# A change to a kernel

A Trainium2 kernel in raw Bass. Each change is traced through the code before it is run; then its result is given, and at the end why.

## The inputs

From the reference program:

~~~python
kernel_name = 'mk_adj_preln_d2_adj_64_abb032'
_drawn_inputs = setup_inputs
def setup_inputs(seed: int = 0):
    np.random.seed(seed)
    _w = jnp.asarray
    def _rec_inputs():
        import jax
        import jax.numpy as jnp
        _gk = jax.random.key(seed)
        x = -0.006082 + 1.001 * jax.random.normal(jax.random.fold_in(_gk, 1), (8192, 64), jnp.float32)
        _a = jax.random.bernoulli(jax.random.fold_in(_gk, 2), 0.000976562, (8192, 8192))
        _a = jnp.logical_or(_a, jnp.swapaxes(_a, -1, -2))
        _a = jnp.logical_or(_a, jnp.eye(8192, dtype=bool))
        adj = _a.astype(jnp.int32)
        return x, adj
    x, adj = _rec_inputs()
    def _L0_gnn_setup():
        import jax, jax.numpy as jnp
        import numpy as np
        ALPHA = 0.2
        NEG_INF = -9000000000000000.0
        key = jax.random.key(seed)
        k1, k2, k3, k4 = jax.random.split(key, 4)
        N, F_IN, F_OUT = (1024, 64, 64)
        h = jax.random.normal(k1, (N, F_IN), dtype=jnp.float32)
        adj = jax.random.randint(k2, (N, N), 0, 2, dtype=jnp.int32)
        lim_W = 1.414 * np.sqrt(6.0 / (F_IN + F_OUT))
        W = jax.random.uniform(k3, (F_IN, F_OUT), minval=-lim_W, maxval=lim_W, dtype=jnp.float32)
        lim_a = 1.414 * np.sqrt(6.0 / (2 * F_OUT + 1))
        a = jax.random.uniform(k4, (2 * F_OUT, 1), minval=-lim_a, maxval=lim_a, dtype=jnp.float32)
        return {'h': h, 'adj': adj, 'W': W, 'a': a}
    _L0_gnn_all = _L0_gnn_setup()
    _L0_gnn_in = {k: v for k, v in _L0_gnn_all.items() if k in ('W', 'a', )}
    del _L0_gnn_all
    def _L1_gnn_setup():
        import jax, jax.numpy as jnp
        import numpy as np
        N = 8192
        F_IN = 64
        F_OUT = 64
        ALPHA = 0.2
        NEG_INF = -9000000000000000.0
        key = jax.random.key(seed)
        k1, k2, k3, k4 = jax.random.split(key, 4)
        h = jax.random.normal(k1, (N, F_IN), dtype=jnp.float32)
        adj = jax.random.randint(k2, (N, N), 0, 2, dtype=jnp.int32)
        W = jax.random.normal(k3, (F_OUT, F_IN), dtype=jnp.float32) * (1.0 / np.sqrt(F_IN))
        a = jax.random.normal(k4, (2 * F_OUT,), dtype=jnp.float32) * (1.0 / np.sqrt(2 * F_OUT))
        return {'h': h, 'adj': adj, 'W': W, 'a': a}
    _L1_gnn_all = _L1_gnn_setup()
    _L1_gnn_in = {k: v for k, v in _L1_gnn_all.items() if k in ('W', 'a', )}
    del _L1_gnn_all
    return {
        "x": x,
        "adj": adj,
        "L0_gnn_W": _L0_gnn_in["W"],
        "L0_gnn_a": _L0_gnn_in["a"],
        "L1_gnn_W": _L1_gnn_in["W"],
        "L1_gnn_a": _L1_gnn_in["a"],
    }
def setup_inputs(seed=0):
    import zlib
    import numpy as np
    out = dict(_drawn_inputs(seed))
    spreads = {}
    factors = {}
    for name, (base, spread) in spreads.items():
        noise = np.random.default_rng([zlib.crc32(name.encode()), seed]).standard_normal(out[name].shape)
        drawn = base * np.exp(spread * noise) if base else spread * noise
        out[name] = jnp.asarray(drawn.astype(out[name].dtype))
    for name, factor in factors.items():
        out[name] = (out[name] * factor).astype(out[name].dtype)
    return out
~~~

## The kernel

This version passes the check below. Parts that the changes do not touch are left out, as marked.

~~~python
from contextlib import ExitStack
import numpy as np
import concourse.bass as bass
from concourse import mybir
ALU = mybir.AluOpType
ACT = mybir.ActivationFunctionType
AX = mybir.AxisListType
F32 = mybir.dt.float32
BF16 = mybir.dt.bfloat16
FP16 = mybir.dt.float16
FP8 = mybir.dt.float8e4
I32 = mybir.dt.int32
U16 = mybir.dt.uint16
U8 = mybir.dt.uint8
P = 128
# ... lines 16 to 23 left out
SEED = 2.0 ** -80
FAR = 1e30
def gat2_kernel(nc, x, adj, w0, a0, w1, a1, out):
    N, F = x.shape
    TILES = N // P
    GT = 4
    GROUP = GT * P
    GROUPS = N // GROUP
    GTS = (4, 8)
    LGROUPS = tuple(TILES // gt for gt in GTS)
    CTS = (8, 4)
    CHUNKS = tuple(TILES // ct for ct in CTS)
# ... lines 36 to 43 left out
    STEPS = N // LW
    GSTEPS = GT * STEPS
    PACE = GSTEPS // CHUNKS[0]
    AHEAD = 6 * PACE
# ... lines 48 to 50 left out
    H = F + 1
    PARTS = 2
    PIECE = PARTS * H
    COLS = (0, PIECE, 2 * PIECE, 3 * PIECE)
    TOP = 2.0 ** 14
    QT = TILES // 4
    QB = QT // GT
    SB = 8
    SPLITS = TILES // SB
    TOG = 4
    EARLY = 3
    SPANS = (((0, 4),), ((0, EARLY), (EARLY, 4)))
    TURN = (0, 4)
    PROJ = (2, 6)
    ALL = 2 * GSTEPS
    FINISH = 6
    assert GSTEPS == 2 * GROUPS and NAT == 8 and AHEAD == 24 and STAGES == 8
    assert all(c % TOG == 0 and u == CPU * ct and BLOCK == ct * gt * P
               for c, u, ct, gt in zip(CHUNKS, UTS, CTS, GTS))
    def steps_at(c, limit):
        return [s for s in range(AHEAD + c * PACE, AHEAD + (c + 1) * PACE) if s < limit]
    def words_at(c, limit):
        done = [s + 1 for s in range(AHEAD + (c - 2) * PACE, AHEAD + (c - 1) * PACE) if (s + 1) % STEPS == 0]
# ... lines 74 to 87 stand in the diff
    def chunk(L, g, c):
        return g * CHUNKS[L] + (LAYER[L] + c)
    def where(L, r, e, side):
        if L == 0:
# ... lines 92 to 98 left out
    with ExitStack() as ctx:
        def sb(name, shape, dt):
            return ctx.enter_context(nc.sbuf_tensor(name, shape, dt))
        def sem(name):
            return ctx.enter_context(nc.semaphore(name))
        x1 = nc.dram_tensor("x1_scratch", (N, F), F32)
        s_dram = nc.dram_tensor("s_scratch", (2, N), F32)
        d_dram = nc.dram_tensor("d_scratch", (2, N), F32)
        y_general = nc.dram_tensor("y_general", (2, N, F), F32)
        psum = ctx.enter_context(nc.psum_tensor("psum", [P, 8, 512], F32))
        words = sb("words", [P, TILES, N // BITS], U16)
# ... lines 110 to 127 left out
        ident = sb("ident", [P, P], F32)
        pack_w = sb("pack_w", [P, WPT], BF16)
        ones_w = sb("ones_w", [P, P], BF16)
        seed_w = sb("seed_w", [P, COLS[3]], BF16)
        seed = sb("seed", [P, H], F32)
        seed_part = sb("seed_part", [P, H], BF16)
        seed_sum = sb("seed_sum", [P, H], F32)
# ... lines 135 to 139 left out
        mean = sb("mean", [P, TILES], F32)
        var = sb("var", [P, TILES], F32)
# ... lines 142 to 178 left out
        xall = (toggle[:, 0:4 * TILES * F].bitcast(F32).rearrange("p (t f) -> p t f", t=TILES),
# ... lines 180 to 187 left out
        square = ([work_f[:, q * QT * F:(q + 1) * QT * F].rearrange("p (t f) -> p t f", t=QT) for q in range(4)],
# ... lines 189 to 217 left out
        apart = sem("apart")
        const_pe = sem("const_pe")
        x_in = [sem(f"x_in{q}") for q in range(4)]
        chain = sem("chain")
# ... lines 222 to 228 stand in the diff
        ht_ready = sem("ht_ready")
        wh_mm = sem("wh_mm")
        s_turn = sem("s_turn")
        s_copied = sem("s_copied")
# ... lines 233 to 240 left out
        whmean_mm = sem("whmean_mm")
        seed_step = sem("seed_step")
        seed_ready = sem("seed_ready")
# ... lines 244 to 286 left out
        def when_unsafe(eng, L, body):
            eng.wait_ge(unsafe_ready, L + 1)
            flag_value = eng.value_load(unsafe[0:1, L:L + 1], min_val=0, max_val=2)
            with eng.If(flag_value > 0):
                body()
        def settled(eng):
            eng.sem_inc(apart, 1)
# ... lines 294 to 298 left out
        def _(sp):
            sp.dma_start(wrow[:, 0, :], w0).then_inc(const_in, 16)
            sp.dma_start(wrow[:, 1, :], w1).then_inc(const_in, 16)
            for k in range(2):
                sp.dma_start(acol[:, 0, k:k + 1], a0[k * F:(k + 1) * F, :]).then_inc(const_in, 16)
                sp.dma_start(acol[:, 1, k:k + 1], a1[k * F:(k + 1) * F].unsqueeze(1)).then_inc(const_in, 16)
            def load_x(L, q0, q1):
                src = src_of[L].rearrange("(t p) f -> p t f", p=P)
                for q in range(q0, q1):
                    sp.dma_start(xall[L][:, q * QT:(q + 1) * QT, :], src[:, q * QT:(q + 1) * QT, :]).then_inc(x_in[q], 16)
# ... lines 309 to 326 left out
            def load_row(L, g):
# ... lines 328 to 332 left out
                sp.dma_start(into[:, g % 2, :] if isinstance(g, int) else into[:, bass.ds(g % 2, 1), :].rearrange("p o i -> p (o i)"),
                             s_dram[L:L + 1, bass.ds(g * rows, rows)].to_broadcast((P, rows))).then_inc(row_in, 16)
            def general(L):
                sp.wait_ge(gen_d_copied[L], 1)
                sp.dma_start(d_dram[L].rearrange("(t p) -> t p", p=P), d_turned).then_inc(gen_d_stored[L], 16)
                sp.wait_ge(gen_d_stored[L], 16)
                with sp.Fori(0, TILES) as r:
                    sp.dma_start(x_gen, src_of[L].rearrange("(t p) f -> t p f", p=P)[bass.ds(r, 1)]
                                 .rearrange("t p f -> (t p) f")).then_inc(gen_x_in[L], 16)
                    for c in range(LC):
                        sp.wait_ge(gen_masked[L], r * LC + (c + 1))
                        settled(sp)
                        sp.dma_start(adj_chunk, adj_t[bass.ds(r, 1), :, c, :].rearrange("r p w -> (r p) w")
                                     ).then_inc(gen_in[L], 16)
                        sp.dma_start(d_row, d_dram[L:L + 1, c * LW:(c + 1) * LW].to_broadcast((P, LW))
                                     ).then_inc(gen_in[L], 16)
                    sp.wait_ge(gen_y[L], r + 1)
                    settled(sp)
                    sp.dma_start(y_general[L].rearrange("(t p) f -> t p f", p=P)[bass.ds(r, 1)]
                                 .rearrange("t p f -> (t p) f"), y_gen).then_inc(gen_y_stored[L], 16)
                    sp.wait_ge(gen_y_stored[L], (r + 1) * 16)
                    settled(sp)
# ... lines 355 to 365 left out
            with sp.Fori(2, GROUPS) as g:
                sp.wait_ge(masks_ready, (g - 1) * CHUNKS[0])
# ... lines 368 to 370 left out
            sp.wait_ge(conv, GROUPS * GSTEPS + STAGES)
# ... lines 372 to 375 left out
            when_unsafe(sp, 0, lambda: replace(0, EARLY, 4, 2))
            load_x(1, EARLY, 4)
            store_s(1)
            when_unsafe(sp, 1, lambda: general(1))
            load_row(1, 0)
            load_row(1, 1)
            with sp.Fori(2, LGROUPS[1]) as g:
                sp.wait_ge(masks_ready, (g - 1) * CHUNKS[1] + LAYER[1])
# ... lines 384 to 388 left out
            when_unsafe(sp, 1, lambda: replace(1, 0, 4, 1))
        @block.scalar
        def _(act):
            act.sem_inc(stored, 2)
            act.sem_inc(bank_free, GT)
            def store_words(g, k):
                r = g * GT + k
                act.wait_ge(packed, (r + 1) * STEPS + NAT)
                settled(act)
# ... lines 398 to 412 stand in the diff
                for b in range(b0, b1):
                    act.wait_ge(turned, L * GROUPS + b + 1)
                    nc.scalar.activation(ht[:, b % 2, :], psum[:, TURN[L] + b % 2, 0:2 * P], ACT.Relu
                                         ).then_inc(ht_ready, 1)
                    if L == 0 and b % 8 == 7:
                        store_words(0, b // 8)
            def prepare(L):
                act.wait_ge(s_turn, L + 1)
                nc.scalar.copy(s_turned, psum[0:TILES, TURN[L], 0:P]).then_inc(s_copied, 1)
                act.wait_ge(exp_in, L + 1)
                nc.scalar.activation(dg[:, 0, :], sd[:, :, 1], ACT.Exp, bias=shift[:, 0:1])
# ... lines 424 to 429 stand in the diff
                            act.wait_ge(scaled[e], i * 2 + (L * SPLITS + k + 1))
                            settled(act)
                            nc.scalar.copy(parts[e][:, bass.ds((i * 2 + k) * SB, SB), 0, 0:F],
                                           rest[:, e, k, :, :]).then_inc(hi_ready[e], 1)
                if L == 0:
                    store_words(0, 2)
                    for i in range(SPLITS // 2):
# ... lines 437 to 439 left out
                else:
                    with act.Fori(0, SPLITS // 2) as i:
                        round_off(i)
            def general(L):
                act.wait_ge(gen_d_turn[L], 1)
                nc.scalar.copy(d_turned, psum[0:TILES, TURN[L] + 1, 0:P]).then_inc(gen_d_copied[L], 1)
                with act.Fori(0, TILES) as r:
                    for c in range(LC):
                        act.wait_ge(gen_scores[L], r * LC + (c + 1))
                        settled(act)
                        nc.scalar.activation(scores[c], scores[c], ACT.Exp, bias=minus_max).then_inc(gen_probs[L], 1)
                    for c in range(LC):
                        act.wait_ge(gen_turned[L], r * LC + (c + 1))
                        act.wait_ge(gen_mm[L], r * LC + (c + 1))
                        settled(act)
                        nc.scalar.copy(probs_t, psum[:, 0:2, :].rearrange("p b (t i) -> p (b t) i", i=P)
                                       ).then_inc(gen_lhs[L], 1)
                    act.wait_ge(gen_neg[L], r + 1)
                    settled(act)
                    nc.scalar.activation(th0[:, 0, :], hneg0[:, 0, :], ACT.Tanh, scale=0.5).then_inc(gen_tanh[L], 1)
                act.wait_ge(gen_y[L], TILES)
# ... lines 461 to 471 left out
            def take_sums(L, g, side):
                gt = GTS[L]
                act.wait_ge(sums_free, g + (L * LGROUPS[0] + 1))
                for r in range(gt):
# ... lines 476 to 478 left out
                    else:
                        act.wait_ge(chunk_used, chunk(L, g, CHUNKS[L] - 1) + (TOG + 1))
# ... lines 481 to 492 left out
            def group(L, g, limit, first, side=0):
                act.wait_ge(row_in, (g + (L * LGROUPS[0] + 1)) * 16)
                for c in range(CHUNKS[L]):
# ... lines 496 to 499 left out
                    if not first:
                        if L == 0 and c == 1:
                            take_sums(0, g - 1, 0)
                        if L == 0 and c == 5:
                            tanh(0, g - 1)
                        if L == 1 and c == 2:
                            take_sums(1, g - 1, 1 - side)
# ... lines 507 to 529 stand in the diff
                group(1, h * 2 + 2, 0, False, 0)
            group(1, LGROUPS[1] - 1, 0, False, 1)
            take_sums(1, LGROUPS[1] - 1, 1)
            tanh(1, LGROUPS[1] - 1)
        @block.gpsimd
        def _(pool):
            nc.gpsimd.memset(ident[:, :], 0.0).then_inc(const_pool, 1)
            pool.wait_ge(const_pool, 1)
            nc.gpsimd.affine_select(out=ident[:, :], in_=ident[:, :], compare_op=ALU.not_equal, fill=1.0, base=0,
# ... lines 539 to 549 left out
            pool.wait_ge(x_in[2], 16)
# ... lines 551 to 559 left out
        def _(dve):
            dve.sem_inc(conv, STAGES)
            dve.sem_inc(wh_free, 2)
            dve.sem_inc(parts_ready[0], 2)
            dve.sem_inc(parts_ready[1], 2)
            dve.sem_inc(sums_free, 1)
            links = [0]
            def link(ins):
                links[0] += 1
                ins.then_inc(chain, 1)
                dve.wait_ge(chain, links[0])
            def constants():
# ... lines 572 to 574 left out
                nc.vector.memset(seed[:, F:H], SEED)
                nc.vector.memset(seed_w[:, :], 0.0).then_inc(const_dve, 1)
# ... lines 577 to 582 left out
                link(nc.vector.tensor_tensor(hot, ident[:, :], power, ALU.mult))
                link(nc.vector.tensor_reduce(packing_sum, hot.rearrange("p (b w e) -> p w b e", b=8, w=WPT), AX.XY,
                                             ALU.add))
                nc.vector.tensor_copy(pack_w[:, :], packing_sum).then_inc(const_dve, 1)
                dve.wait_ge(const_pe, 1)
                nc.vector.tensor_copy(wcol[:, :, :], psum[0:F, 0, 0:2 * F].rearrange("p (l f) -> p l f", l=2)
                                      ).then_inc(const_dve, 1)
                dve.wait_ge(const_pe, 2)
                nc.vector.tensor_copy(waug[0:F, :, 0, F:F + 2], psum[0:F, 1, 0:4].rearrange("p (l k) -> p l k", l=2))
                nc.vector.tensor_copy(waug[0:F, 0, 0, 0:F], wrow[:, 0, :])
                nc.vector.tensor_copy(waug[0:F, 1, 0, 0:F], wcol[:, 1, :]).then_inc(const_dve, 1)
            def convert(eights, s):
                dve.wait_ge(stage_in[s % STAGES], (eights + (s // STAGES + 1)) * 16)
# ... lines 596 to 626 stand in the diff
                dve.wait_ge(std_ready, L + span + 1)
                link(nc.vector.reciprocal(rstd[:, t], std[:, t]))
                link(nc.vector.tensor_tensor(newton[:, t], rstd[:, t], rstd[:, t], ALU.mult))
                link(nc.vector.tensor_tensor(newton[:, t], newton[:, t], var[:, t], ALU.mult))
                link(nc.vector.tensor_scalar(newton[:, t], newton[:, t], -0.5, 1.5, ALU.mult, ALU.add))
                link(nc.vector.tensor_tensor(rstd[:, t], rstd[:, t], newton[:, t], ALU.mult))
            def take_wh(L, i):
                for k in range(QB):
                    b = i * QB + k
                    if L == 0:
                        convert(0, 4 + b)
                    dve.wait_ge(wh_mm, b + (L * GROUPS + 1))
                    got = psum[:, PROJ[L] + k % 2, 0:GT * (F + 2)].rearrange("p (t f) -> p t f", t=GT)
                    t = bass.ds(b * GT, GT)
                    nc.vector.tensor_tensor(wh[:, t, :], got[:, :, 0:F],
                                            rstd[:, t].unsqueeze(2).to_broadcast((P, GT, F)), ALU.mult)
                    nc.vector.tensor_tensor(sd[:, t, :], got[:, :, F:F + 2],
                                            rstd[:, t].unsqueeze(2).to_broadcast((P, GT, 2)),
                                            ALU.mult).then_inc(wh_free, 1)
                    dve.wait_ge(wh_free, b + (L * GROUPS + 3))
                    ins = nc.vector.tensor_reduce(block_top[:, bass.ds(b, 1)], wh[:, t, :], AX.XY, ALU.max,
                                                  apply_absolute_value=True)
                ins.then_inc(tops_found, 1)
            def prepare(L):
                dve.wait_ge(wh_free, 2 + (L + 1) * GROUPS)
                dve.wait_ge(tops_found, (L + 1) * 4)
                link(nc.vector.tensor_scalar(minus_d[:, :], sd[:, :, 1], -1.0, None, ALU.mult))
                nc.vector.tensor_reduce(tops[:, 0:1], sd[:, :, 1], AX.X, ALU.max)
                nc.vector.tensor_reduce(tops[:, 2:3], minus_d[:, :], AX.X, ALU.max)
                nc.vector.tensor_reduce(tops[:, 1:2], block_top[:, :], AX.X, ALU.max).then_inc(dmax_part, 1)
                if L == 0:
                    for s in range(20, 28):
                        convert(0, s)
                nc.vector.tensor_scalar(steep_d[:, :], sd[:, :, 1], STEEP, None, ALU.mult)
                dve.wait_ge(dmax_ready, L + 1)
                nc.vector.tensor_scalar(shift[:, 0:1], top[:, 0:1], -1.0, None, ALU.mult)
                nc.vector.tensor_scalar(shift[:, 1:2], top[:, 0:1], -LEAK, None, ALU.mult)
                link(nc.vector.tensor_scalar(shift[:, 3:4], top[:, 1:2], 1.0, 1.0 / TOP, ALU.max, ALU.mult))
                nc.vector.reciprocal(shift[:, 2:3], shift[:, 3:4])
                link(nc.vector.tensor_tensor(beyond[:, 0:1], top[:, 0:1], top[:, 2:3], ALU.add))
                nc.vector.tensor_scalar(beyond[:, 0:1], beyond[:, 0:1], SPREAD, None, ALU.is_gt)
                link(nc.vector.tensor_scalar(beyond[:, 1:2], top[:, 1:2], TALL, None, ALU.is_gt))
                nc.vector.tensor_tensor(unsafe[:, L:L + 1], beyond[:, 0:1], beyond[:, 1:2], ALU.add
                                        ).then_inc(unsafe_ready, 1)
                link(nc.vector.tensor_scalar(zc[:, 0, :], sd[:, :, 0], top[:, 0:1], None, ALU.add))
                link(nc.vector.tensor_scalar(zc[:, 1, :], zc[:, 0, :], LEAK, None, ALU.mult))
# ... lines 673 to 678 stand in the diff
                dve.sem_inc(factors, 1)
                for e in range(2):
                    ins = nc.vector.tensor_copy(parts[e][:, :, 0, F], dg[:, e, :])
                link(ins)
                for e in range(2):
                    nc.vector.tensor_tensor(parts[e][:, :, 1, F], dg[:, e, :], parts[e][:, :, 0, F], ALU.subtract)
                def split(i):
                    for e in range(2):
                        dve.wait_ge(parts_ready[e], i * 2 + (L * SPLITS + 2))
                    for k in range(2):
                        t = bass.ds((i * 2 + k) * SB, SB)
                        for e in range(2):
                            nc.vector.tensor_tensor(rest[:, e, k, :, :], wh[:, t, :],
                                                    dg[:, e, t].unsqueeze(2).to_broadcast((P, SB, F)),
                                                    ALU.mult).then_inc(scaled[e], 1)
                    if L == 0:
                        for s in range(28 + 7 * i, 35 + 7 * i):
                            convert(0, s)
                    for k in range(2):
                        t = bass.ds((i * 2 + k) * SB, SB)
                        for e in range(2):
# ... lines 700 to 738 stand in the diff
                with dve.Fori(0, TILES) as r:
                    done = [0]
                    def link(ins):
                        done[0] += 1
                        ins.then_inc(gen_step[L], 1)
                        dve.wait_ge(gen_step[L], r * GEN_STEPS + done[0])
                    for c in range(LC):
                        dve.wait_ge(gen_in[L], r * (LC * 32) + (c + 1) * 32)
                        link(nc.vector.tensor_scalar(scores[c], adj_chunk, 0, None, ALU.is_gt))
                        link(nc.vector.tensor_tensor(masked_d, scores[c], d_row, ALU.mult))
                        link(nc.vector.tensor_scalar(scores[c], scores[c], FAR, -FAR, ALU.mult, ALU.add))
                        link(nc.vector.tensor_tensor(scores[c], scores[c], masked_d, ALU.add))
                        dve.sem_inc(gen_masked[L], 1)
                        link(nc.vector.tensor_reduce(chunk_max[:, c:c + 1], scores[c], AX.X, ALU.max))
                    link(nc.vector.tensor_copy(s_cur, sd[:, bass.ds(r, 1), 0]))
                    link(nc.vector.tensor_reduce(row_max, chunk_max, AX.X, ALU.max))
                    link(nc.vector.tensor_tensor(row_max, row_max, s_cur, ALU.add))
                    link(nc.vector.tensor_scalar(row_leak, row_max, LEAK, None, ALU.mult))
                    link(nc.vector.tensor_tensor(row_max, row_max, row_leak, ALU.max))
                    link(nc.vector.tensor_scalar(minus_max, row_max, -1.0, None, ALU.mult))
                    for c in range(LC):
# ... lines 760 to 762 left out
                        dve.sem_inc(gen_scores[L], 1)
# ... lines 764 to 780 left out
                    dve.sem_inc(gen_y[L], 1)
# ... lines 782 to 808 left out
            def masks(L, g, c, between):
# ... lines 810 to 819 left out
                if c % CPU == 0:
                    dve.wait_ge(unpacked, g * (CHUNKS[L] // CPU) + ((LAYER[L] + c) // CPU + 1))
# ... lines 822 to 828 left out
            def finish(L, g, step):
                gg = g + L * LGROUPS[0]
                gt = GTS[L]
                before = gg * FINISH
                parts4, sum1, inv, h, hn = sums_of[L], total_of[L], rden_of[L], tmp_of[L], hneg_of[L]
                if step == 0:
                    dve.wait_ge(bank_free, g * gt + (L * TILES + gt + GT))
                    nc.vector.tensor_tensor(parts4[:, :, 0:2, :], parts4[:, :, 0:2, :], parts4[:, :, 2:4, :],
                                            ALU.add).then_inc(finish_step, 1)
                if step == 1:
                    dve.wait_ge(finish_step, before + 1)
                    nc.vector.tensor_tensor(sum1[:, :, :], parts4[:, :, 0, :], parts4[:, :, 1, :],
                                            ALU.add).then_inc(finish_step, 1)
                if step == 2:
                    dve.wait_ge(finish_step, before + 2)
                    dve.sem_inc(sums_free, 1)
                    nc.vector.reciprocal(inv[:, :, :], sum1[:, :, F:H]).then_inc(finish_step, 1)
                if step == 3:
                    dve.wait_ge(finish_step, before + 3)
                    nc.vector.tensor_tensor(h[:, :, :], sum1[:, :, 0:F], inv[:, :, :].to_broadcast((P, gt, F)),
                                            ALU.mult).then_inc(finish_step, 1)
                if step == 4:
                    dve.wait_ge(finish_step, before + 4)
                    nc.vector.tensor_scalar(hn[:, :, :], h[:, :, :], 0.0, None, ALU.min).then_inc(neg_ready, 1)
                if step == 5:
                    dve.wait_ge(tanh_ready, gg + 1)
                    nc.vector.scalar_tensor_tensor(hn[:, :, :], ex_of[L][:, :, :], 1.0, th_of[L][:, :, :], ALU.add,
                                                   ALU.mult).then_inc(finish_step, 1)
                if step == 6:
                    dve.wait_ge(xt_in, (gg + 1) * 16)
                    nc.vector.scalar_tensor_tensor(h[:, :, :], h[:, :, :], 0.0, x_tiles[L][:, :, :], ALU.max,
                                                   ALU.add).then_inc(finish_step, 1)
                if step == 7:
                    dve.wait_ge(finish_step, before + FINISH)
                    if not (isinstance(g, int) and gg == 0):
                        dve.wait_ge(y_stored, gg * 16)
                    nc.vector.tensor_tensor(y_tiles[L][:, :, :], hn[:, :, :], h[:, :, :], ALU.add).then_inc(y_ready, 1)
            def finish_between(L, g, c, k):
                if L == 0:
# ... lines 868 to 873 left out
                    if c == 7 and k == 0:
                        finish(0, g, 7)
                elif k == 1:
                    if 5 <= c < 10:
                        finish(1, g, c - 5)
                    if c == 11:
                        finish(1, g, 6)
                    if c == 14:
                        finish(1, g, 5)
                    if c == 15:
                        finish(1, g, 7)
            def group(L, g, limit, first):
                if L == 0:
                    dve.wait_ge(stored, g * GT + (GT + 2))
                for c in range(CHUNKS[L]):
                    if c % CPU == 0:
                        unpack(L, g, c // CPU)
                    def between(k):
                        if L == 0:
                            for s in steps_at(c, limit)[(0, 1, 2)[k]:(1, 2, PACE)[k]]:
                                convert((g + 1) * (GSTEPS // 8), s)
                        if not first:
# ... lines 896 to 923 stand in the diff
            for step in (0, 1, 2, 3, 4, 6, 5, 7):
                finish(1, LGROUPS[1] - 1, step)
        @block.tensor
        def _(pe):
            pe.sem_inc(packed, NAT)
            pe.sem_inc(chunk_used, TOG)
            def constants():
                pe.wait_ge(const_in, 96)
                pe.wait_ge(const_pool, 2)
                for l in range(2):
                    ins = nc.tensor.transpose(psum[0:F, 0, l * F:(l + 1) * F], wrow[:, l, :], ident[0:F, 0:F])
                ins.then_inc(const_pe, 1)
                pe.wait_ge(const_dve, 3)
                nc.tensor.matmul(psum[0:F, 1, 0:2], wcol[:, 0, :], acol[:, 0, :], start=True, stop=True)
                nc.tensor.matmul(psum[0:F, 1, 2:4], wrow[:, 1, :], acol[:, 1, :], start=True, stop=True
# ... lines 939 to 941 left out
            def pack(g, s):
                step = g * GSTEPS + s
                k = s // STEPS
                pe.wait_ge(conv, step + (STAGES + 1))
# ... lines 946 to 954 left out
            def prepare(L):
                def turn(b):
                    if b % QB == 0:
                        pe.wait_ge(centred, 4 * L + b // QB + 1)
# ... lines 959 to 963 left out
                def project(b):
                    pe.wait_ge(ht_ready, L * GROUPS + b + 1)
                    pe.wait_ge(wh_free, L * GROUPS + b + 1)
# ... lines 967 to 977 left out
                for b in range(GROUPS):
                    late = L == 1 and b + 1 == EARLY * QB
                    if 0 < b < GROUPS - 1 and not late:
# ... lines 981 to 986 left out
                pe.wait_ge(wh_free, 2 + (L + 1) * GROUPS)
                nc.tensor.transpose(psum[0:TILES, TURN[L], 0:P], sd[:, :, 0], ident[:, :]).then_inc(s_turn, 1)
                if L == 0:
                    for s in range(20, 28):
                        pack(0, s)
                for k in range(TILES // 8):
                    ins = nc.tensor.matmul(psum[:, PROJ[L] + 1, 0:8 * F], ones[:, :],
# ... lines 994 to 999 stand in the diff
            def general(L):
                nc.tensor.transpose(psum[0:TILES, TURN[L] + 1, 0:P], sd[:, :, 1], ident[:, :]).then_inc(gen_d_turn[L], 1)
                pe.sem_inc(gen_mm[L], 1)
                with pe.Fori(0, TILES) as r:
                    for c in range(LC):
                        pe.wait_ge(gen_probs[L], r * LC + (c + 1))
                        settled(pe)
                        for k in range(LT):
                            ins = nc.tensor.transpose(psum[:, k // 4, (k % 4) * P:(k % 4 + 1) * P],
                                                      scores[c][:, k * P:(k + 1) * P], ident[:, :])
                        ins.then_inc(gen_turned[L], 1)
                        pe.wait_ge(gen_lhs[L], r * LC + (c + 1))
                        settled(pe)
                        for k in range(LT):
                            t = c * LT + k
                            ins = nc.tensor.matmul(psum[:, 2, 0:F], probs_t[:, k, :], wh[:, t, :],
                                                   start=t == 0, stop=t == TILES - 1)
                        ins.then_inc(gen_mm[L], 1)
# ... lines 1018 to 1031 left out
            def group(L, g, limit, side=0):
                for c in range(CHUNKS[L]):
# ... lines 1034 to 1039 left out
                    for r in range(GTS[L]):
                        if c == 0:
                            seed_bank(L, g, r, side)
                        for j in range(CTS[L]):
                            t = c * CTS[L] + j
                            for e, mask in ((0, tog[L][:, c % TOG, j, r * P:(r + 1) * P]),
                                            (1, bits[L][:, (c // CPU) % UNPACKED, (c % CPU) * CTS[L] + j, r * P:(r + 1) * P])):
                                bank, third = where(L, r, e, side)
                                ins = nc.tensor.matmul(psum[:, bank, COLS[third]:COLS[third + 1]], mask.bitcast(FP8),
                                                       parts[e][:, t, :, :].rearrange("p k h -> p (k h)"),
                                                       start=False, stop=(c == CHUNKS[L] - 1 and j == CTS[L] - 1),
                                                       skip_group_check=True)
                        if c == CHUNKS[L] - 1 and r < GTS[L] - 1:
                            ins.then_inc(bank_done, 1)
                    ins.then_inc(chunk_used, 1)
                    if L == 0:
                        for s in steps_at(c, limit)[2:]:
# ... lines 1057 to 1067 stand in the diff
                if L == 0:
                    with pe.Fori(0, GROUPS - 2) as g:
                        group(0, g, ALL)
                    group(0, GROUPS - 2, GSTEPS)
                    group(0, GROUPS - 1, 0)
                else:
                    with pe.Fori(0, LGROUPS[1] // 2) as h:
# ... lines 1075 to 1091 left out
~~~

## The check

Each version is built for the chip and then run in the instruction-level simulator with its race detector on. The run must end, and the outputs must be finite and agree with the reference within bounds. A version can fail by a data race, a semaphore race, a deadlock, NaN or inf, wrong values, a read of memory that it has not written, or a refusal by the build. The simulator fills memory that was never written with NaN and refuses most reads of bytes that still belong to an earlier tile.

## Change 1, to the kernel above

~~~diff
--- before.py
+++ after.py
@@ -74,14 +74,18 @@
         return [d // STEPS - 1 for d in done if d <= limit]
     def own_tiles(L, g, c):
         if L == 1:
-            return int(c % 4 != 3)
+            return int(c % 4 != 3 and not (isinstance(g, int) and g == 0 and c < 4))
         return int(c % 2 == 1 or (isinstance(g, int) and g >= GROUPS - 2))
     def own_up_to(L, g, c):
         here = sum(own_tiles(L, g, k) for k in range(c + 1))
         usual = sum(own_tiles(0, 0, k) for k in range(CHUNKS[0]))
         before_last = (GROUPS - 2) * usual
         if L == 1:
-            return g * sum(own_tiles(1, 0, k) for k in range(CHUNKS[1])) + (before_last + 2 * CHUNKS[0] + here)
+            start = before_last + 2 * CHUNKS[0]
+            if isinstance(g, int) and g == 0:
+                return start + here
+            first, each = [sum(own_tiles(1, h, k) for k in range(CHUNKS[1])) for h in range(2)]
+            return (g - 1) * each + (start + first + here)
         if isinstance(g, int) and g >= GROUPS - 2:
             return before_last + (g - (GROUPS - 2)) * CHUNKS[0] + here
         return g * usual + here
@@ -222,7 +226,6 @@
         centred = sem("centred")
         squared = sem("squared")
         var_sums = sem("var_sums")
-        squares_used = sem("squares_used")
         var_ready = sem("var_ready")
         std_ready = sem("std_ready")
         turned = sem("turned")
@@ -398,15 +401,15 @@
                 nc.scalar.copy(words[:, :, bass.ds(r * WPT, WPT)],
                                psum[:, 4 + k % 2, 0:TILES * WPT].rearrange("p (t w) -> p t w", t=TILES)
                                ).then_inc(stored, 1)
-            def normalise(L, span):
+            def square_of(L, q):
+                act.wait_ge(centred, 4 * L + q + 1)
+                if L == 1 and q >= 2:
+                    act.wait_ge(var_sums, 4 * L + q - 1)
+                nc.scalar.activation(square[L][q], xall[L][:, q * QT:(q + 1) * QT, :], ACT.Square
+                                     ).then_inc(squared, 1)
+            def root(L, span):
                 q0, q1 = SPANS[L][span]
                 t = slice(q0 * QT, q1 * QT)
-                for q in range(q0, q1):
-                    act.wait_ge(centred, 4 * L + q + 1)
-                    if q >= q0 + 2 and L == 1:
-                        act.wait_ge(squares_used, q - 1)
-                    nc.scalar.activation(square[L][q], xall[L][:, q * QT:(q + 1) * QT, :], ACT.Square
-                                         ).then_inc(squared, 1)
                 act.wait_ge(var_ready, L + span + 1)
                 nc.scalar.activation(std[:, t], var[:, t], ACT.Sqrt).then_inc(std_ready, 1)
             def rectify(L, b0, b1):
@@ -424,6 +427,7 @@
                 nc.scalar.activation(dg[:, 1, :], sd[:, :, 1], ACT.Exp, bias=shift[:, 1:2], scale=LEAK)
                 nc.scalar.activation(uv[:, 0, :], zc[:, 2, :], ACT.Exp)
                 nc.scalar.activation(uv[:, 1, :], zc[:, 3, :], ACT.Exp).then_inc(exp_ready, 1)
+                when_unsafe(act, L, lambda: general(L))
                 def round_off(i):
                     for k in range(2):
                         for e in range(2):
@@ -507,23 +511,28 @@
                         if L == 1 and c == 13:
                             tanh(1, g - 1)
             act.wait_ge(const_dve, 2)
-            normalise(0, 0)
+            for q in range(4):
+                square_of(0, q)
+            root(0, 0)
             rectify(0, 0, GROUPS)
             prepare(0)
-            when_unsafe(act, 0, lambda: general(0))
             group(0, 0, ALL, True)
             with act.Fori(1, GROUPS - 2) as g:
                 group(0, g, ALL, False)
             group(0, GROUPS - 2, GSTEPS, False)
             group(0, GROUPS - 1, 0, False)
             take_sums(0, GROUPS - 1, 0)
+            square_of(1, 0)
+            square_of(1, 1)
             tanh(0, GROUPS - 1)
-            normalise(1, 0)
-            rectify(1, 0, EARLY * QB)
-            normalise(1, 1)
+            square_of(1, 2)
+            root(1, 0)
+            rectify(1, 0, (EARLY - 1) * QB)
+            square_of(1, EARLY)
+            rectify(1, (EARLY - 1) * QB, EARLY * QB)
+            root(1, 1)
             rectify(1, EARLY * QB, GROUPS)
             prepare(1)
-            when_unsafe(act, 1, lambda: general(1))
             group(1, 0, 0, True)
             with act.Fori(0, LGROUPS[1] // 2 - 1) as h:
                 group(1, h * 2 + 1, 0, False, 1)
@@ -596,31 +605,23 @@
                 dve.wait_ge(packed, eights * 8 + (s + 1))
                 nc.vector.tensor_scalar(natural[:, s % NAT, :], stage[:, s % STAGES, :], 0.0, None,
                                         ALU.is_gt).then_inc(conv, 1)
-            def normalise(L, span):
+            def centre(L, q):
+                t = slice(q * QT, (q + 1) * QT)
+                dve.wait_ge(x_in[q], 16 * (L + 1))
+                link(nc.vector.tensor_reduce(mean[:, t], xall[L][:, t, :], AX.X, ALU.add))
+                link(nc.vector.tensor_scalar(mean[:, t], mean[:, t], -1.0 / F, None, ALU.mult))
+                nc.vector.tensor_tensor(xall[L][:, t, :], xall[L][:, t, :],
+                                        mean[:, t].unsqueeze(2).to_broadcast((P, QT, F)),
+                                        ALU.add).then_inc(centred, 1)
+            def spread_of(L, q):
+                t = slice(q * QT, (q + 1) * QT)
+                dve.wait_ge(squared, 4 * L + q + 1)
+                nc.vector.tensor_reduce(var[:, t], square[L][q], AX.X, ALU.add).then_inc(var_sums, 1)
+            def variance(L, span):
                 q0, q1 = SPANS[L][span]
-                def spread_of(q):
-                    t = slice(q * QT, (q + 1) * QT)
-                    dve.wait_ge(squared, 4 * L + q + 1)
-                    nc.vector.tensor_reduce(var[:, t], square[L][q], AX.X, ALU.add).then_inc(var_sums, 1)
-                    if L == 1:
-                        dve.sem_inc(squares_used, 1)
-                for q in range(q0, q1):
-                    t = slice(q * QT, (q + 1) * QT)
-                    dve.wait_ge(x_in[q], 16 * (L + 1))
-                    link(nc.vector.tensor_reduce(mean[:, t], xall[L][:, t, :], AX.X, ALU.add))
-                    link(nc.vector.tensor_scalar(mean[:, t], mean[:, t], -1.0 / F, None, ALU.mult))
-                    nc.vector.tensor_tensor(xall[L][:, t, :], xall[L][:, t, :],
-                                            mean[:, t].unsqueeze(2).to_broadcast((P, QT, F)),
-                                            ALU.add).then_inc(centred, 1)
-                    if q > q0:
-                        spread_of(q - 1)
-                spread_of(q1 - 1)
+                t = slice(q0 * QT, q1 * QT)
                 dve.wait_ge(var_sums, 4 * L + q1)
-                t = slice(q0 * QT, q1 * QT)
                 nc.vector.tensor_scalar(var[:, t], var[:, t], 1.0 / F, EPS, ALU.mult, ALU.add).then_inc(var_ready, 1)
-                if L == 0:
-                    for s in range(4):
-                        convert(0, s)
             def invert_std(L, span):
                 q0, q1 = SPANS[L][span]
                 t = slice(q0 * QT, q1 * QT)
@@ -673,6 +674,7 @@
                 link(nc.vector.tensor_tensor(newton[:, :], zc[:, 0, :], zc[:, 1, :], ALU.max))
                 nc.vector.tensor_tensor(zc[:, 2, :], zc[:, 0, :], newton[:, :], ALU.subtract)
                 nc.vector.tensor_tensor(zc[:, 3, :], zc[:, 1, :], newton[:, :], ALU.subtract).then_inc(exp_in, 1)
+                when_unsafe(dve, L, lambda: general(L))
                 dve.wait_ge(exp_ready, L + 1)
                 nc.vector.tensor_scalar(uv[:, :, :], uv[:, :, :], shift[:, 3:4], None, ALU.mult)
                 link(nc.vector.tensor_scalar(dg[:, :, :], dg[:, :, :], shift[:, 2:3], None, ALU.mult))
@@ -700,39 +702,37 @@
                             dve.wait_ge(hi_ready[e], i * 2 + (L * SPLITS + k + 1))
                             nc.vector.tensor_tensor(parts[e][:, t, 1, 0:F], rest[:, e, k, :, :], parts[e][:, t, 0, 0:F],
                                                     ALU.subtract).then_inc(parts_ready[e], 1)
-                if L == 0:
-                    for i in range(SPLITS // 2):
-                        split(i)
-                else:
-                    with dve.Fori(0, SPLITS // 2) as i:
-                        split(i)
-                plant(L)
+                            if i > 0 and i * 4 + k * 2 + e - 4 < 9:
+                                plant(L, i * 4 + k * 2 + e - 4)
+                for i in range(SPLITS // 2):
+                    split(i)
                 dve.wait_ge(parts_ready[1], (L + 1) * SPLITS + 2)
                 dve.wait_ge(parts_ready[0], (L + 1) * SPLITS + 2)
-            def plant(L):
-                done = [0]
-                def step(ins):
-                    done[0] += 1
-                    ins.then_inc(seed_step, 1)
-                    dve.wait_ge(seed_step, L * 8 + done[0])
-                dve.wait_ge(whmean_mm, L + 1)
-                step(nc.vector.tensor_reduce(seed[:, 0:F], psum[:, PROJ[L] + 1, 0:8 * F].rearrange("p (t f) -> p f t", t=8),
-                                             AX.X, ALU.add))
-                step(nc.vector.tensor_scalar(seed[:, 0:F], seed[:, 0:F], SEED / N, None, ALU.mult))
-                for part in range(3):
-                    if part:
-                        step(nc.vector.tensor_tensor(seed[:, :], seed[:, :], seed_part[:, :], ALU.subtract))
-                    step(nc.vector.tensor_copy(seed_part[:, :], seed[:, :]))
-                    if part:
-                        ins = nc.vector.scalar_tensor_tensor(seed_sum[:, :], seed_part[:, :], ident[:, part:part + 1],
-                                                             seed_sum[:, :], ALU.mult, ALU.add)
-                    else:
-                        ins = nc.vector.tensor_scalar(seed_sum[:, :], seed_part[:, :], ident[:, 0:1], None, ALU.mult)
-                step(ins)
-                nc.vector.tensor_copy(seed_w[:, COLS[0]:COLS[0] + H], seed_sum[:, :])
-                nc.vector.tensor_copy(seed_w[:, COLS[1]:COLS[1] + H], seed_sum[:, :])
-                nc.vector.tensor_copy(seed_w[:, COLS[2]:COLS[2] + H], seed_sum[:, :]).then_inc(seed_ready, 1)
-                nc.vector.memset(seed[:, F:H], SEED)
+            def plant(L, n):
+                if n == 0:
+                    dve.wait_ge(whmean_mm, L + 1)
+                    nc.vector.tensor_reduce(seed[:, 0:F], psum[:, PROJ[L] + 1, 0:8 * F].rearrange("p (t f) -> p f t", t=8),
+                                            AX.X, ALU.add).then_inc(seed_step, 1)
+                else:
+                    dve.wait_ge(seed_step, L * 8 + n)
+                if n == 1:
+                    nc.vector.tensor_scalar(seed[:, 0:F], seed[:, 0:F], SEED / N, None, ALU.mult).then_inc(seed_step, 1)
+                if n in (2, 4, 6):
+                    nc.vector.tensor_copy(seed_part[:, :], seed[:, :]).then_inc(seed_step, 1)
+                if n == 3:
+                    nc.vector.tensor_scalar(seed_sum[:, :], seed_part[:, :], ident[:, 0:1], None, ALU.mult)
+                if n in (5, 7):
+                    ins = nc.vector.scalar_tensor_tensor(seed_sum[:, :], seed_part[:, :], ident[:, n // 2 - 1:n // 2],
+                                                         seed_sum[:, :], ALU.mult, ALU.add)
+                    if n == 7:
+                        ins.then_inc(seed_step, 1)
+                if n in (3, 5):
+                    nc.vector.tensor_tensor(seed[:, :], seed[:, :], seed_part[:, :], ALU.subtract).then_inc(seed_step, 1)
+                if n == 8:
+                    for k in range(3):
+                        ins = nc.vector.tensor_copy(seed_w[:, COLS[k]:COLS[k] + H], seed_sum[:, :])
+                    ins.then_inc(seed_ready, 1)
+                    nc.vector.memset(seed[:, F:H], SEED)
             GEN_STEPS = 5 * LC + 6 + 3 * LC + 3 + 7
             def general(L):
                 dve.sem_inc(gen_masked[L], 1)
@@ -896,28 +896,46 @@
                             finish_between(L, g - 1, c, k)
                     masks(L, g, c, between)
             constants()
-            normalise(0, 0)
+            centre(0, 0)
+            centre(0, 1)
+            spread_of(0, 0)
+            centre(0, 2)
+            spread_of(0, 1)
+            centre(0, 3)
+            spread_of(0, 2)
+            spread_of(0, 3)
+            variance(0, 0)
+            for s in range(4):
+                convert(0, s)
             invert_std(0, 0)
             for i in range(4):
                 take_wh(0, i)
             prepare(0)
-            when_unsafe(dve, 0, lambda: general(0))
             group(0, 0, ALL, True)
             with dve.Fori(1, GROUPS - 2) as g:
                 group(0, g, ALL, False)
             group(0, GROUPS - 2, GSTEPS, False)
             group(0, GROUPS - 1, 0, False)
-            for step in range(8):
+            centre(1, 0)
+            centre(1, 1)
+            for step in range(5):
                 finish(0, GROUPS - 1, step)
-            normalise(1, 0)
+            centre(1, 2)
+            for step in (6, 5, 7):
+                finish(0, GROUPS - 1, step)
+            for q in range(EARLY):
+                spread_of(1, q)
+            variance(1, 0)
             invert_std(1, 0)
-            with dve.Fori(0, EARLY) as i:
+            for i in range(EARLY - 1):
                 take_wh(1, i)
-            normalise(1, 1)
+            centre(1, EARLY)
+            take_wh(1, EARLY - 1)
+            spread_of(1, EARLY)
+            variance(1, 1)
             invert_std(1, 1)
             take_wh(1, EARLY)
             prepare(1)
-            when_unsafe(dve, 1, lambda: general(1))
             group(1, 0, 0, True)
             with dve.Fori(1, LGROUPS[1]) as g:
                 group(1, g, 0, False)
@@ -994,6 +1012,7 @@
                                            wh[:, k * 8:(k + 1) * 8, :].rearrange("p t f -> p (t f)"),
                                            start=k == 0, stop=k == TILES // 8 - 1)
                 ins.then_inc(whmean_mm, 1)
+                when_unsafe(pe, L, lambda: general(L))
                 if L == 0:
                     for s in range(28, GSTEPS + AHEAD):
                         pack(0, s)
@@ -1057,11 +1076,9 @@
                             pack(g + 1, s)
             constants()
             prepare(0)
-            when_unsafe(pe, 0, lambda: general(0))
             for L in range(2):
                 if L == 1:
                     prepare(1)
-                    when_unsafe(pe, 1, lambda: general(1))
                 for e in range(2):
                     pe.wait_ge(parts_ready[e], (L + 1) * SPLITS + 2)
                 pe.wait_ge(seed_ready, L + 1)
~~~

### Trace

1. Hunks, in order.
- `own_tiles`/`own_up_to`: layer 1, group 0, chunks 0 to 3 own no tile; the running count is rebased.
- `squares_used` is removed.
- ACT `normalise` splits into `square_of` (waits `centred`, `var_sums`) and `root`.
- ACT `prepare`: `when_unsafe(general)` moves in after `exp_ready`.
- ACT main: squares, roots and `rectify` are reordered around the last layer-0 `take_sums` and `tanh`.
- DVE `normalise` splits into `centre`, `spread_of`, `variance`.
- DVE `prepare`: `when_unsafe` after `exp_in`.
- `plant` is cut into nine pieces inside `split`, now unrolled; touches `seed`, `seed_part`, `seed_sum`, `seed_w`, `seed_step`, PSUM bank `PROJ[L] + 1`.
- DVE main: `centre(1, q)` moves ahead of and between the last `finish` steps.
- PE: `when_unsafe` moves after `whmean_mm`.

2. Counts. TILES 64, GROUPS 16, CHUNKS (8, 16), SPLITS 8. `usual` = 4, `before_last` = 56, `start` = 72. Layer 1: `each` = 12; `first` = 9, as chunks 0, 1, 2 drop and chunk 3 was already 0. For g = 0, c = 3 the count is 72; c = 15 gives 81. For g = 1, c = 0: 0 + 72 + 9 + 1 = 82, continuous. For g = 7, c = 15: 72 + 81 + 12 = 165 = 72 + 9 + 7·12. Group 0 is passed as the int 0 on ACT and DVE. The callers are left out.

3. Plant schedule. n = 4i + 2k + e − 4 for i > 0: i = 1 gives 0 to 3, i = 2 gives 4 to 7, i = 3 gives 8, then 9 to 11 are skipped. Increments of `seed_step`: n = 0, 1, 2 one each, n = 3 the subtract, 4 the copy, 5 the subtract, 6 the copy, 7 the sum. Total 8 per layer; piece n waits `L * 8 + n`, so piece 8 waits 8 (16 in layer 1). The `ident` columns are 0, `5 // 2 - 1` = 1, `7 // 2 - 1` = 2, as with `part` before. The arithmetic is unchanged.

4. `seed_sum` hazards. Piece 3 writes it with no increment; piece 5 reads it. Is that read ordered? Piece 3's subtract follows the write on the DVE queue and raises `seed_step` to 4; pieces 4 and 5 wait 4 and 5. The Trainium skill, page "PSUM — Partial Sum Buffer", states that the VectorE queue is strict FIFO; the page "VectorE: DVE Perf Modes" warns that a same-engine read after write needs a semaphore or an intervening op, and both stand here. Piece 5's write to piece 7's read is covered alike through counts 6 and 7. Piece 4 overwrites `seed_part` only after count 4, which follows both readers in piece 3. The layer-0 `memset(seed[:, F:H])` is read at layer 1 piece 2, after many linked steps.

5. PSUM bank 3 (7 in layer 1) read in piece 0 waits `whmean_mm` ≥ L + 1. The PE's group matmuls still wait `seed_ready`, raised in piece 8. ACT `round_off` needs only `scaled`, raised before each piece, so the pieces add no cycle with ACT.

6. `when_unsafe` moves. Each engine waits `unsafe_ready` ≥ L + 1, raised by DVE after `dmax_ready` and before `exp_in`. ACT's wait follows `exp_in`; DVE's follows its own increment; PE's follows `whmean_mm`. Does DVE need PE work placed after the new wait? The packs 28 onward come later, but DVE's converts before `unsafe_ready` are s ≤ 27, needing `packed` ≥ 28 = 8 + 20 packs, all issued earlier. No cycle. Whether the `general` body runs depends on `SPREAD` and `TALL`, which are left out.

7. Layer-0 normalisation. DVE order centre 0, 1, spread 0, centre 2, spread 1, centre 3, spread 2, 3 equals the old loop. `variance(0, 0)` waits `var_sums` 4; converts 0 to 3 follow as before. Identical.

8. Layer-1 square buffers. The old wait was `squares_used` ≥ q − 1 only for q = 2 in span 0. The new one waits `var_sums` ≥ 4 + q − 1: 5 for q = 2, 6 for q = 3. Those counts are `spread_of(1, 0)` and `spread_of(1, 1)`; each is the increment on the reduce itself, a true completion signal. One engine increments `var_sums` in order, so each count names one reduce.

9. Is there a cycle at the layer boundary? DVE: `centre(1, 0)`, `centre(1, 1)` wait `x_in` ≥ 32. In SP, `load_x(1, EARLY, 4)` is visible after `replace(0, EARLY, 4, 2)`; the load of quarters 0 to 2 sits in left-out lines after `sp.wait_ge(conv, GROUPS * GSTEPS + STAGES)` = 520, reached in group 14 (steps below limit 32). Quarters 0 to 2 hold tiles 0 to 47, groups 0 to 11, stored long before group 15 finishes. The further waits of that load are left out.
ACT: `take_sums(0, 15)` needs `sums_free` ≥ 16, raised in finish step 2 of group 14, inside DVE group 15. `square_of(1, 0)`, `(1, 1)` need `centred` 5, 6, given before the finish steps. `tanh(0, 15)` needs finish step 4, which precedes `centre(1, 2)`. Step 5 waits `tanh_ready` 16, satisfied. `square_of(1, 2)` waits `centred` 7 and `var_sums` 5; DVE reaches `spread_of(1, 0)` after step 7, needing `squared` 5, already given. `spread_of(1, 2)` waits 7, then `variance(1, 0)` waits 7, `root(1, 0)` waits `var_ready` 2. The chain runs through.

10. Late quarter. QB = 4. ACT rectifies b = 0 to 7, then `square_of(1, 3)` waits `centred` 8. DVE first does `take_wh(1, 0)`, `(1, 1)`, needing projections b ≤ 7, needing `ht_ready` from exactly those rectifies. `centre(1, 3)` waits `x_in[3]` ≥ 32, which depends on the store of group 15's y, produced at step 7 earlier. ACT then rectifies 8 to 11, DVE `take_wh(1, 2)` completes, `spread_of(1, 3)` waits `squared` 8, `variance(1, 1)` raises `var_ready` 3, `root(1, 1)`, rectify 12 to 15 with `centred` 8 met for the PE. No wait is circular. `centre(1, 3)` touches `mean` and `xall` tiles 48 to 63 only.

11. Aliasing. `square_of(1, 0)` and `(1, 1)` now write `square[1][0..1]` before `tanh(0, 15)` and finish steps 5 and 7, and `centre(1, 0)` writes `xall[1]` before `tanh(0, 15)` and all the finish steps. Do these bytes overlap a layer-0 buffer? ACT reaches them after `take_sums(0, 15)`, whose wait on `chunk_used` for the last chunk closes any overlap with masks or parts read by the PE. `xall[1]` is already written by the DMA at that time in the old code, so its bytes are free once `x_in` ≥ 32. Overlap of `square[1]` with the finish buffers is defined in left-out lines.

12. Weighing. Counts on `seed_step`, `var_sums`, `centred`, `squared` and the own-tile total agree, and no cycle appears in printed lines. The riskiest new access is the early write of `square[1][0]`, held against the PE by the `chunk_used` wait in `take_sums` and against reuse by the `var_sums` wait. Residual doubt lies in left-out buffer definitions and load waits. The forecast is a pass.

Verdict before the run: it passes the check (chance of passing: 62 in 100).

### Result

The version passed the check. It also gave the right result on a Trainium2 chip.

## Why change 1 passed

A near version failed with a data race:

~~~text
RaceCondition: Single-core race (core 0)
WRITE(seed_part) without proper synchronization with prior op READ(seed_part) which is DVE instruction #201, but this WRITE is only synchronized with DVE instructions through #200.
Prior Instruction I-3287 : DVE TensorScalarPtr out=[dt.float32@seed_sum_set:[[65, 128], [1, 65]]] in=[dt.bfloat16@seed_part_set:[[65, 128], [1, 65]], dt.float32@ident_set+1:[[128, 128], [1, 1]], dt.float32@seed_sum_set:[[65, 128], [1, 65]]] op0=AluOpType.mult reverse0=False op1=AluOpType.add reverse1=False apply_transpose=False is_tensor_scalar_addr=False is_scalar_tensor_tensor=True is_tensor_tensor_scan=False negate_second_output=False 
[cut]
~~~

From that version to this one:

~~~diff
--- before.py
+++ after.py
@@ -227,5 +227,4 @@
         squared = sem("squared")
         var_sums = sem("var_sums")
-        squares_used = sem("squares_used")
         var_ready = sem("var_ready")
         std_ready = sem("std_ready")
@@ -406,5 +405,5 @@
                 act.wait_ge(centred, 4 * L + q + 1)
                 if L == 1 and q >= 2:
-                    act.wait_ge(squares_used, q - 1)
+                    act.wait_ge(var_sums, 4 * L + q - 1)
                 nc.scalar.activation(square[L][q], xall[L][:, q * QT:(q + 1) * QT, :], ACT.Square
                                      ).then_inc(squared, 1)
@@ -619,6 +618,4 @@
                 dve.wait_ge(squared, 4 * L + q + 1)
                 nc.vector.tensor_reduce(var[:, t], square[L][q], AX.X, ALU.add).then_inc(var_sums, 1)
-                if L == 1:
-                    dve.sem_inc(squares_used, 1)
             def variance(L, span):
                 q0, q1 = SPANS[L][span]
@@ -723,6 +720,4 @@
                 if n in (2, 4, 6):
                     nc.vector.tensor_copy(seed_part[:, :], seed[:, :]).then_inc(seed_step, 1)
-                if n in (3, 5):
-                    nc.vector.tensor_tensor(seed[:, :], seed[:, :], seed_part[:, :], ALU.subtract).then_inc(seed_step, 1)
                 if n == 3:
                     nc.vector.tensor_scalar(seed_sum[:, :], seed_part[:, :], ident[:, 0:1], None, ALU.mult)
@@ -732,4 +727,6 @@
                     if n == 7:
                         ins.then_inc(seed_step, 1)
+                if n in (3, 5):
+                    nc.vector.tensor_tensor(seed[:, :], seed[:, :], seed_part[:, :], ALU.subtract).then_inc(seed_step, 1)
                 if n == 8:
                     for k in range(3):
~~~

The weak spot is the reuse of `seed_part` in `plant`. Pieces 2, 4 and 6 overwrite it with `tensor_copy(seed_part[:, :], seed[:, :])`. Pieces 3 and 5 each read it twice: in the op that writes `seed_sum`, which carries no increment, and in the subtract, which carries `then_inc(seed_step, 1)`.

Here `if n in (3, 5)` stands after both `seed_sum` branches, so the subtract is the last reader. It raises counts 4 and 6, which pieces 4 and 6 wait for in `dve.wait_ge(seed_step, L * 8 + n)`.

The near version had that block first. Its message names the prior op: the `scalar_tensor_tensor` with `ident_set+1`, piece 5, DVE instruction #201. The write is synchronized only through #200, the subtract just before it, which raises count 6; the next write of `seed_part` is piece 6's copy, which waits for that count. Piece 3 had the same order there, but piece 4 also follows a `hi_ready` wait, which ACT satisfies after a `scaled` op that DVE issues later than piece 3. The `squares_used` lines differ too; the message does not name them.

The rule comes from the message: a wait covers DVE instructions up to the compute instruction that incremented, and a later reader that no other wait or explicit drain covers is unordered against an overwrite on the same engine. The Trainium skill, page "VectorE: DVE Perf Modes", measures only read after write on one engine. The kernel before the change was protected the same way: its subtract `step` followed the uncounted `seed_sum` op. No run of the near version on a chip is shown.

The trace in hindsight. Step 4 decided it: piece 4 overwrites `seed_part` "only after count 4, which follows both readers in piece 3". It did not state piece 6's overwrite at count 6, the near version's race, though the same order closes it. Step 12 ranked `square[1][0]` riskiest instead.

Steps 2, 6, 9, 10 and 11 rested on left-out lines: the `own_up_to` callers, `SPREAD` and `TALL`, the load waits, the PE's `turn` order and the `square[1]` definition. The run settles those doubts for the paths it took; whether `general` ran is not shown.

To carry over. When a chain of ops on one engine is split or reordered and only some carry `then_inc`, check for each reused scratch buffer that the count awaited before the overwrite comes from its last reader or a later compute instruction, or from a signal issued behind a wait or an explicit drain that covers that reader, or that an explicit drain stands between that reader and the overwrite.
